# A change to a kernel

A Trainium2 kernel in raw Bass. Each change is traced through the code before it is run; then its result is given, and at the end why.

## The inputs

From the reference program:

~~~python
kernel_name = 'mk_seq_preln_d1_jaxref_r8_15c86d'
~~~

The reference program's inputs, by name, type and shape:

~~~text
L0_attn_x: float32 [32, 256, 128]
L0_attn_W_hg: float32 [384, 128]
L0_attn_b_hg: float32 [384]
L0_attn_W_out: float32 [128, 192]
L0_attn_b_out: float32 [128]
L0_attn_h0: float32 [192]
L0_ffn_ln1_g: float32 [128]
L0_ffn_ln1_b: float32 [128]
L0_ffn_ln2_g: float32 [128]
L0_ffn_ln2_b: float32 [128]
L0_ffn_Wq: float32 [128, 128]
L0_ffn_Wk: float32 [128, 128]
L0_ffn_Wv: float32 [128, 128]
L0_ffn_Wo: float32 [128, 128]
L0_ffn_Wg: float32 [128, 8]
L0_ffn_W1: float32 [8, 128, 512]
L0_ffn_b1: float32 [8, 512]
L0_ffn_W2: float32 [8, 512, 128]
L0_ffn_b2: float32 [8, 128]
~~~

## The kernel

This version passes the check below. Parts that the changes do not touch are left out, as marked.

~~~python
from contextlib import ExitStack
import numpy as np
import concourse.bass as bass
from concourse import mybir
ALU = mybir.AluOpType
ACT = mybir.ActivationFunctionType
AX = mybir.AxisListType
F32 = mybir.dt.float32
F16 = mybir.dt.float16
I32 = mybir.dt.int32
U32 = mybir.dt.uint32
P = 128
D = 128
NB, SL = 32, 256
T = NB * SL
NT = T // P
NG = NT // 4
# ... lines 18 to 22 left out
H, DH = 16, 8
NE, F = 8, 512
FC = F // P
BS = 256
# ... lines 27 to 41 left out
C_ID = 0
# ... lines 43 to 54 left out
def layer_kernel(nc, x, w_hg, b_hg, w_out, b_out, h0, g1, be1, g2, be2, wq, wk, wv, wo, wg, w1, b1,
# ... lines 56 to 62 left out
    with ctx:
# ... lines 64 to 67 left out
        bank = [ctx.enter_context(nc.psum_tensor(f"bank{k}", [P, 512], F32)) for k in range(8)]
        cst = sb("cst", [P, C_END])
        ident = cst[:, C_ID:C_ID + P]
# ... lines 71 to 78 left out
        Z = sb("Z", [P, NT, D])
        zflat = Z[:, :, :].rearrange("p n d -> p (n d)")
# ... lines 81 to 94 left out
        wos = sb("wos", [P, D])
# ... lines 96 to 102 left out
        VA = [sb(f"VA{s}", [P, 16, 64]) for s in range(2)]
# ... lines 104 to 137 left out
        CNT = view(SL)
# ... lines 139 to 166 left out
        gat = [Z, MH]
# ... lines 168 to 174 left out
        more_in = sem("more_in")
# ... lines 176 to 211 left out
        z_act = sem("z_act")
        z_pool = sem("z_pool")
# ... lines 214 to 235 left out
        cn_ready = sem("cn_ready")
        cnt_done = sem("cnt_done")
        cnt_ready = sem("cnt_ready")
        wo_done = sem("wo_done")
        x3_ready = sem("x3_ready")
# ... lines 241 to 250 left out
        lg_read = sem("lg_read")
# ... lines 252 to 258 left out
        lg_done = sem("lg_done")
# ... lines 260 to 271 left out
        b1_added = sem("b1_added")
# ... lines 273 to 280 left out
        gat_in = [sem(f"gat_in{k}") for k in range(1 + NG - GRP0[1])]
# ... lines 282 to 293 left out
        def group_at(b):
            j, g = divmod(b, 4)
            return 2 * j + g if b >= 0 and g < 2 and j < LAST else None
# ... lines 297 to 328 left out
        def _(sp):
            def load_x(j):
                sp.dma_start(octet(X, j), x_tok[:, 8 * j:8 * j + 8, :]).then_inc(x_in[j], 16)
            def par(dst, src):
                sp.dma_start(dst, src, allow_slow_non_contiguous=True).then_inc(params_in, 16)
            def per_channel(h, col, src):
                for c, lo, hi, u, at_ in ((0, 0, 64, 0, 0), (1, 64, 96, 0, 0), (1, 0, 32, 1, 32), (2, 32, 96, 1, 0)):
                    par(col[64 * h + at_:64 * h + at_ + hi - lo, :, c:c + 1], src[lo:hi, u::2])
            def more(dst, src):
                sp.dma_start(dst, src).then_inc(more_in, 16)
# ... lines 339 to 344 left out
            for k, src in enumerate((wq, wk, wv)):
                sp.dma_start(w3_in[:, k, :], src).then_inc(qkv_in, 16)
# ... lines 347 to 357 left out
            for k, src in enumerate((g1, be1, g2, be2)):
                par(aff[:, k:k + 1], src)
            par(wos[:, :], wo)
# ... lines 361 to 384 left out
            for i in range(NG):
# ... lines 386 to 431 left out
            for i in range(NG):
                sp.wait_ge(comb, i + 1)
                sp.dma_start(out_tok[:, 4 * i:4 * i + 4, :], ob[i % 2]).then_inc(o_out[i % 2], 16)
            for s in range(2):
                sp.wait_ge(o_out[s], 16 * NG // 2)
        @block.gpsimd
        def _(pool):
# ... lines 439 to 443 left out
            def scaled(dst, src, j, n, t):
                return nc.gpsimd.tensor_scalar(dst, src, rr[j % 2][:, n, t:t + 1], nmr[j % 2][:, n, t:t + 1],
                                               ALU.mult, ALU.add)
# ... lines 447 to 503 left out
            nc.gpsimd.tensor_copy(id16[:, :], ident).then_inc(id_ready, 1)
# ... lines 505 to 511 left out
            def power3(j):
                if j >= 2:
                    pool.wait_ge(z_act, 2 * j - 2)
                    pool.wait_ge(z_pool, 2 * j - 2)
# ... lines 516 to 525 left out
            def zed(i):
                j, k = i // 2, 4 * (i % 2) + 3
                scaled(Z[:, 4 * i + 3, :], X[:, 4 * i + 3, :], j, 0, k).then_inc(z_pool, 1)
# ... lines 529 to 541 left out
            def expand(b):
# ... lines 543 to 545 left out
                src = V32[:, 2 * b:2 * b + 2, :].rearrange("p k (h e d) -> p (k h) e d", e=2, d=DH)
                dst = VA[b % 2][:, :, :].rearrange("p a c -> p (a c)")
                for gg in range(2):
                    last = nc.gpsimd.tensor_copy(
                        VA[b % 2][:, :, 48 * gg:48 * gg + DH], src[:, :, gg, :])
                    last.then_inc(va_ready, 1)
            def split_weight(k):
                e, src = k % NE, wst[k % 2][:, :]
                if k < NE:
                    whi, wlo = w1h[:, e, :], w1l[:, e, :]
                else:
                    src = src.rearrange("p (c d) -> p c d", d=D)
                    whi, wlo = w2p[:, e, :, 0, :], w2p[:, e, :, 1, :]
                pool.wait_ge(wst_in[k % 2], 16 * (k // 2 + 1))
                if k < NE:
                    pool.wait_ge(b1_done, k + 1)
                    nc.gpsimd.tensor_scalar(src, src, aff[:, 2:3], 1.0, ALU.mult, ALU.mult).then_inc(w1_own, 1)
                    pool.wait_ge(w1_own, k + 1)
                nc.gpsimd.tensor_copy(whi, src).then_inc(wsplit, 1)
                pool.wait_ge(wsplit, 2 * k + 1)
                nc.gpsimd.tensor_tensor(wlo, src, whi, ALU.subtract).then_inc(wsplit, 1)
# ... lines 567 to 571 left out
            def moments5(j):
# ... lines 573 to 576 left out
                small5(T_, ssum[:, :], mom[:, :, 1], mom[:, :, 4], ALU.add)
                small5(T_, sdif[:, :], mom[:, :, 1], mom[:, :, 4], ALU.subtract)
                small5(T_, sm2[:, :], mom[:, :, 2], mom[:, :, 5], ALU.add)
                pool.wait_ge(ln5_own, 7 * j + 3)
                small5(S_, mean[0][:, :], ssum[:, :], 0.5, 0.0, ALU.mult, ALU.add)
                small5(T_, sq[:, :], sdif[:, :], sdif[:, :], ALU.mult)
                pool.wait_ge(ln5_own, 7 * j + 5)
                small5(S_, sq[:, :], sq[:, :], D / 4.0, 0.0, ALU.mult, ALU.add)
                pool.wait_ge(ln5_own, 7 * j + 6)
                small5(T_, sq[:, :], sm2[:, :], sq[:, :], ALU.add)
                pool.wait_ge(ln5_own, 7 * j + 7)
                S_(vv[0][:, 0, :], sq[:, :], 1.0 / D, EPS, ALU.mult, ALU.add).then_inc(norm5, 1)
                pool.wait_ge(norm5, j + 1)
                T_(rr[0][:, 0, :], vv[0][:, 0, :], mhalf[:, 0, :], ALU.pow).then_inc(rs5, 1)
            def normed5(j, g):
# ... lines 592 to 595 left out
                for t in range(4 * g, 4 * g + 4):
                    last = nc.gpsimd.tensor_scalar(xh[j % 2][:, t, :], Z[:, 8 * j + t, :], mean[0][:, t:t + 1],
# ... lines 598 to 607 left out
            def base(j):
                nc.gpsimd.tensor_tensor(octet(X, j), octet(X, j), octet(Z, j), ALU.add).then_inc(base_ready, 1)
# ... lines 610 to 675 left out
        def _(act):
            def copy(dst, src):
                return nc.scalar.activation(dst, src, ACT.Copy)
# ... lines 679 to 686 left out
            def hi1(j):
                act.wait_ge(tp1, j + 1)
                for h in range(2):
                    last = copy(HTS[:, 0, 1024 * j + 512 * h:1024 * j + 512 * h + 512], bank[4 + 2 * (j % 2) + h][:, :])
                last.then_inc(xt_hi, 1)
            act.wait_ge(zero_ready, 1)
            for s in range(2, 4):
                qk = QK[s][:, :, :, :].rearrange("p g c t -> p (g c t)")
                for k in range(4):
                    last = copy(qk[:, 512 * k:512 * k + 512], zero)
# ... lines 697 to 703 left out
            copy(bqkv[:, :], bank[3][:, 0:3]).then_inc(b3_ready, 1)
# ... lines 705 to 718 left out
            def zed(i):
                j = i // 2
                act.wait_ge(nmr3, j + 1)
                for t in range(3):
                    k = 4 * (i % 2) + t
                    last = nc.scalar.activation(Z[:, 4 * i + t, :], X[:, 4 * i + t, :], ACT.Identity,
                                                bias=nmr[j % 2][:, 0, k:k + 1], scale=rr[j % 2][:, 0, k:k + 1])
                last.then_inc(z_act, 1)
            def hi3(i):
                act.wait_ge(tp3, i + 1)
                if i >= 2:
                    act.wait_ge(qkv_done, i - 1)
                copy(htg[i % 2][:, 0, :], bank[6 + i % 2][:, :]).then_inc(ht_hi, 1)
            def parts3(i):
                s = i % 2
                act.wait_ge(qkv_done, i + 1)
                if i >= 2:
                    act.wait_ge(hl_out[s], 16 * (i // 2))
                for c in range(2):
                    last = nc.scalar.activation(hl[s][:, :, 2 * c, :],
                                                bank[3 * s + c][:, :].rearrange("p (b t) -> p b t", b=2),
                                                ACT.Identity, bias=bqkv[:, c:c + 1])
                last.then_inc(hi_ready, 1)
                copy(V32[:, 4 * i:4 * i + 4, :], bank[3 * s + 2][:, :].rearrange("p (n d) -> p n d", d=D))\
                    .then_inc(v3_ready, 1)
            act.wait_ge(scan_done, 2 * NCH * NO)
            for i in range(NG + 1):
                if i < NG:
                    zed(i)
                    hi3(i)
                if i >= 1:
                    parts3(i - 1)
            def exp_step(t):
                act.wait_ge(st_done, t + 1)
                if t >= 8:
                    act.wait_ge(pv_done, t // 4 - 1)
                nc.scalar.activation(PT[t % 8], bank[3 + t % 2][:, :], ACT.Exp, scale=DH ** -0.5)\
                    .then_inc(exp_done, 1)
            def max_evac(n):
                act.wait_ge(nmt_done, n + 1)
                if n >= 2:
                    act.wait_ge(nmt_in[(n - 2) % 4], 16 * ((n - 2) // 4 + 1))
                nc.scalar.activation(nmt[n % 2], bank[7][0:H, 0:SL], ACT.Copy, scale=1.0 / MUL)\
                    .then_inc(nmt_ready, 1)
            def ctx_evac(b):
                act.wait_ge(pv_done, 4 * b + 4)
                if b:
                    act.wait_ge(ctt_done, b)
                copy(CT, bank[5][:, :].rearrange("p (a t) -> p a t", a=2)).then_inc(ct_ready, 1)
# ... lines 768 to 773 stand in the diff
                    act.wait_ge(lg_done, k)
                nc.scalar.activation(MT, bank[6][:, :], ACT.Identity, bias=aff[:, 3:4], scale=aff[:, 2:3])\
                    .then_inc(mt_ready, 1)
            def exp_gate(part):
                act.wait_ge(dif_ready, part + 1)
                n = TILE0[part + 1] - TILE0[part]
                nc.scalar.activation(w_2[:, 0:n], dif[:, 0:n], ACT.Exp).then_inc(exp6, 1)
            for s in range(2):
                act.wait_ge(hl_out[s], 16 * NG // 2)
            max_evac(0)
            for b in range(NB + 1):
                for c in range(16):
                    if b < NB:
                        exp_step(16 * b + c)
                    if c == 1 and group_at(b - 7) is not None:
                        mt_evac(group_at(b - 7))
                    for part in range(NP - 1):
                        if c == 2 and b == ROUTE[part] + 2:
                            exp_gate(part)
                    if b > 0 and c == 2:
                        ctx_evac(b - 1)
                    if b + 1 < NB and c == 9:
# ... lines 796 to 801 stand in the diff
                e = act.value_load(blke[0:1, bass.ds(b, 1)], min_val=0, max_val=NE - 1)
                act.wait_ge(up_done, b + 1)
                used(act, gl_ready, b - 1)
                for c in range(FC):
                    last = nc.scalar.activation(G32[s][:, BS * c:BS * c + BS],
                                                bank[2 + 2 * s + c // 2][:, BS * (c % 2):BS * (c % 2) + BS],
                                                ACT.Gelu_apprx_tanh, bias=b1s[:, bass.ds(e * FC + c, 1)])
                last.then_inc(gelu_done, 1)
                used(act, down_done, b - 3)
                act.wait_ge(gelu_done, b + 1)
                copy(GH[q][:, 0:2 * BS], G32[s][:, 0:2 * BS]).then_inc(gh_act, 1)
            def experts(b, q):
                if exists(b + 2):
                    gelu(b + 2, (q + 2) % 4)
            def normed_last():
                act.wait_ge(nmr5, 1)
                act.wait_ge(tp5, 2 * LAST - 2)
                act.wait_ge(mh_ready, LAST - 1)
                for t in range(4):
                    last = nc.scalar.activation(xh[LAST % 2][:, t, :], Z[:, 8 * LAST + t, :], ACT.Identity,
                                                bias=nmr[1][:, 0, t:t + 1], scale=rr[1][:, 0, t:t + 1])
                last.then_inc(xh5a, 1)
            def mt_last():
                for g in range(2):
                    act.wait_ge(tp5, 2 * LAST + g + 1)
                    nc.scalar.activation(MT_last[g], bank[g][:, :], ACT.Identity, bias=aff[:, 3:4],
                                         scale=aff[:, 2:3]).then_inc(mt_ready, 1)
            def hi_last():
                act.wait_ge(xh5a, 1)
                act.wait_ge(xh5d, 1)
                copy(octet(MHL, LAST)[:, :, 0:D], xh[LAST % 2][:, :, :]).then_inc(hi5_ready, 1)
            experts(-2, 2)
            experts(-1, 3)
            normed_last()
            experts(0, 0)
            mt_last()
            experts(1, 1)
            hi_last()
            blocks(act, 2, experts, next_part=lambda p: act.wait_ge(tab_ready, p + 1))
            exp_gate(NP - 1)
        @block.vector
        def _(dve):
# ... lines 844 to 848 left out
            def settled():
                dve.wait_ge(dve_own, count[0])
            def stats(j, buf):
# ... lines 852 to 854 left out
                settled()
            def moments(j, done, second=False):
                s = j % 2
                V.tensor_tensor(ssum[:, :], mom[:, :, 1], mom[:, :, 4], ALU.add)
                V.tensor_tensor(sdif[:, :], mom[:, :, 1], mom[:, :, 4], ALU.subtract)
                own(V.tensor_tensor(sm2[:, :], mom[:, :, 2], mom[:, :, 5], ALU.add))
                settled()
                V.tensor_scalar(mean[s][:, :], ssum[:, :], 0.5, None, ALU.mult)
                own(V.scalar_tensor_tensor(sq[:, :], sdif[:, :], D / 4.0, sdif[:, :], ALU.mult, ALU.mult))
                settled()
                own(V.tensor_tensor(sq[:, :], sm2[:, :], sq[:, :], ALU.add))
                settled()
                if second:
                    V.tensor_scalar(vv[s][:, 1, :], sq[:, :], (1.0 + EPS) / D, EPS * EPS, ALU.mult, ALU.add)
                V.tensor_scalar(vv[s][:, 0, :], sq[:, :], 1.0 / D, EPS, ALU.mult, ALU.add).then_inc(done, 1)
# ... lines 870 to 880 left out
            def lo1(j):
                dve.wait_ge(xt_hi, j + 1)
                for h in range(2):
                    t = slice(1024 * j + 512 * h, 1024 * j + 512 * h + 512)
                    last = V.scalar_tensor_tensor(HTS[:, 1, t], HTS[:, 0, t], -1.0, bank[4 + 2 * (j % 2) + h][:, :],
                                                  ALU.mult, ALU.add)
# ... lines 887 to 889 left out
            for j in range(NO):
# ... lines 891 to 895 left out
                if j == NO - 2:
                    dve.wait_ge(params_in, 16 * NPAR)
                    V.tensor_scalar(bh2[:, 0, :], bhg[:, 0, :], 0.5, None, ALU.add)
# ... lines 899 to 903 left out
            own(V.scalar_tensor_tensor(h0g[:, :], h0s[:, :], 0.5, h0g[:, :], ALU.add, ALU.max))
            settled()
            def values(u):
                s, c = u % 3, u % NCH
                dve.wait_ge(sig_h, u + 1)
                V.scalar_tensor_tensor(gv[s], bank[2 * (u % 2)][:, :], bh2[:, 0, c:c + 1], sh[s], ALU.add, ALU.max)\
# ... lines 910 to 915 left out
            def scans(u):
# ... lines 917 to 920 left out
                for b in range(2):
                    t = slice(SL * b, SL * b + SL)
                    V.tensor_tensor_scan(ot[j % 2][:, c, t], ag[s][:, t], zg[s][:, t], h0g[:, c:c + 1],
                                         ALU.mult, ALU.add).then_inc(scan_done, 1)
            def add_y(j):
                dve.wait_ge(y_done, j + 1)
                for h in range(2):
                    x = tiles(X, 2 * j + h)
                    V.tensor_tensor(x, bank[6 - 2 * (j % 2) + h][:, :].rearrange("p (n d) -> p n d", d=D),
                                    x, ALU.add).then_inc(x1_ready, 1)
# ... lines 931 to 946 left out
            add_y(NO - 2)
            moments3(1)
            add_y(NO - 1)
            def lo3(i):
                dve.wait_ge(ht_hi, i + 1)
                V.scalar_tensor_tensor(htg[i % 2][:, 1, :], htg[i % 2][:, 0, :], -1.0, bank[6 + i % 2][:, :],
                                       ALU.mult, ALU.add).then_inc(ht_lo, 1)
            def parts3(i):
                s = i % 2
                dve.wait_ge(hi_ready, i + 1)
                for c in range(2):
                    last = V.scalar_tensor_tensor(hl[s][:, :, 2 * c + 1, :],
                                                  bank[3 * s + c][:, :].rearrange("p (b t) -> p b t", b=2),
                                                  bqkv[:, c:c + 1], hl[s][:, :, 2 * c, :], ALU.add, ALU.subtract)
                last.then_inc(lo_ready, 1)
            for j in range(NO):
                if j >= 2:
                    dve.wait_ge(z_pool, 2 * j - 2)
                if j >= 1:
                    offsets(j, rs3, nmr3, 2)
                    lo3(2 * j - 1)
                if 1 <= j < NO - 1:
                    moments3(j + 1)
                if j >= 1:
                    parts3(2 * j - 2)
                lo3(2 * j)
                if j >= 1:
                    parts3(2 * j - 1)
            lo3(NG - 1)
            parts3(NG - 2)
            parts3(NG - 1)
            def max_chunk(u):
                n, g, j = u // 16, u // 4 % 4, u % 4
                dve.wait_ge(s_done, u + 1)
                if u % 16 == 0 and n >= 2:
                    dve.wait_ge(nmt_done, n - 1)
                V.tensor_reduce(nmax[n % 2][:, :, 4 * j + g],
                                bank[u % 3][:, :].rearrange("p (q t) -> p q t", q=2),
                                AX.X, ALU.max, negate=True).then_inc(max_done, 1)
            def b1_add(k):
                dve.wait_ge(b1_done, k + 1)
# ... lines 988 to 1007 stand in the diff
                    if j:
                        dve.wait_ge(norm5, j)
                last = V.bn_stats(mom[:, t, :], Z[:, 8 * j + t, :])
                if t == 7:
                    last.then_inc(st5, 1)
            def read_logits(k):
                dve.wait_ge(lg_done, k + 1)
                part = part_of(4 * k)
                g = k - GRP0[part]
                V.tensor_copy(lgs[part][:, 4 * NE * g:4 * NE * g + 4 * NE], bank[7][:, 288:288 + 4 * NE])\
# ... lines 1018 to 1024 stand in the diff
                return v.rearrange("p (e n) -> p e n", e=NE)
            def route(part):
                nt, nb = TILE0[part + 1] - TILE0[part], TAB0[part + 1] - TAB0[part]
                lg, ohs = lgs[part], lgs[part]
                key_, oh1_, oh2_, l2_, cum_ = (v[:, 0:NE * nt] for v in (key, oh1, oh2, l2, cum))
                dst, prd = l2_, key_
                m1, m2, r1, r2, w_1, w_2, dif_, d1f, d2f = (v[:, 0:nt] for v in by_token)
                of_tiles = slice(TILE0[part], TILE0[part + 1])
                of_blocks = slice(TAB0[part], TAB0[part + 1])
                sums = bank[1][:, 0:2 * NE] if part == NP - 1 else bank[7][:, 320:320 + 2 * NE]
                def over_e(v):
                    return v[:, :, None].broadcast_to([P, nt, NE])
                keys = cst[:, None, C_KEY:C_KEY + NE].broadcast_to([P, nt, NE])
                if part < NP - 1:
                    dve.wait_ge(lg_read, GRP0[part + 1])
                dve.wait_ge(ones_ready, 1)
                dve.wait_ge(more_in, 48)
# ... lines 1042 to 1099 stand in the diff
                    step(V.tensor_tensor(off, before, free, ALU.add))
# ... lines 1101 to 1134 stand in the diff
                    if q == 0:
                        yield
                last.then_inc(idx_ready, 1)
                yield
                ends = (endb[0:1, 0:NE], endb[0:1, :], endl[0:1, :])[part]
                ne = 3 * NE if part == 1 else NE
                past = blkc[:, 0:nb * ne].rearrange("p (b e) -> p b e", e=ne)
# ... lines 1142 to 1152 stand in the diff
                    V.tensor_scalar(blke[:, of_blocks], blkf[:, 0:nb], float(NE - 1), None, ALU.min)\
                        .then_inc(tab_ready, 1)
                yield
# ... lines 1156 to 1161 stand in the diff
                for done in (idx_ready, tab_ready, route_done):
                    dve.wait_ge(done, part + 1)
                yield
            routes = [route(part) for part in range(NP - 1)]
            for u in range(LEAD):
# ... lines 1167 to 1174 stand in the diff
                        if 16 * r0 + 14 <= 16 * b + c < 16 * r0 + 30 or 16 * r0 + 38 <= 16 * b + c < 16 * r0 + 79:
                            next(rest, None)
                            if 16 * b + c + LEAD >= 16 * NB:
                                next(rest, None)
                    if b == NB and c < 6:
                        if c == 0:
# ... lines 1181 to 1194 stand in the diff
            def split(b, q):
                dve.wait_ge(gelu_done, b + 1)
                used(dve, down_done, b - 3)
                V.tensor_copy(GH[q][:, 2 * BS:], G32[q % 2][:, 2 * BS:]).then_inc(gh_own, 1)
                dve.wait_ge(gh_act, b + 1)
                dve.wait_ge(gh_own, b + 1)
                V.tensor_tensor(GL[q], G32[q % 2], GH[q], ALU.subtract).then_inc(gl_ready, 1)
            def expert_of(b):
                return dve.value_load(blke[0:1, bass.ds(b, 1)], min_val=0, max_val=NE - 1)
            def y_out(b, s, e=None):
                if e is None:
                    e = expert_of(b)
                dve.wait_ge(down_done, b + 1)
                used(dve, yb_out[s], 8 * (b - s))
                parts = bank[6 + s][:, :].rearrange("p (h k d) -> p h k d", h=2, k=2)
                bias = b2b[:, bass.ds(e, 1), :].broadcast_to([P, 2, D])
                V.tensor_tensor(YB[s], parts[:, :, 1, :], bias, ALU.add).then_inc(y_own, 1)
                dve.wait_ge(y_own, b + 1)
                V.tensor_tensor(YB[s], parts[:, :, 0, :], YB[s], ALU.add).then_inc(yb_ready, 1)
            def experts(b, q):
                if exists(b - 1):
                    y_out(b - 1, (q + 1) % 2)
                if exists(b + 2):
                    split(b + 2, (q + 2) % 4)
            def offsets_last():
                s = LAST % 2
                dve.wait_ge(rs_last, 1)
                V.scalar_tensor_tensor(nmr[s][:, 0, :], mean[s][:, :], -1.0, rr[s][:, 0, :], ALU.mult, ALU.mult)\
                    .then_inc(nmr5, 1)
                dve.wait_ge(tp5, 2 * LAST - 2)
                dve.wait_ge(mh_ready, LAST - 1)
                for t in range(4, 8):
                    last = V.tensor_scalar(xh[s][:, t, :], Z[:, 8 * LAST + t, :], mean[s][:, t:t + 1],
                                           rr[s][:, 0, t:t + 1], ALU.subtract, ALU.mult)
                last.then_inc(xh5d, 1)
# ... lines 1230 to 1235 stand in the diff
                last = V.bn_stats(mom[:, t, :], Z[:, 8 * LAST + t, :])
            own(last)
            settled()
            moments(LAST, norm_last)
            rest = route(NP - 1)
            e = None
            for b in range(-2, 16):
                if b >= 1:
                    y_out(b - 1, (b - 1) % 2, e)
                if b >= 0:
                    e = expert_of(b)
                split(b + 2, (b + 2) % 4)
                if b == -2:
                    offsets_last()
                if b == 1:
                    logits_last()
                for _ in range({1: 2, 5: 5, 6: 0}.get(b, 3) if 1 <= b < 13 else 0):
                    next(rest)
            y_out(15, 1, e)
            split(18, 2)
            for b in range(17, 20):
                experts(b, b % 4)
            blocks(dve, 20, experts, begin=5)
            y_out(NBLK - 1, (NBLK - 1) % 2)
            for _ in rest:
                pass
            dve.wait_ge(base_ready, NO)
            for i in range(NG):
                if i < GRP0[1]:
                    dve.wait_ge(gat_in[0], 32 * HN)
                else:
                    dve.wait_ge(gat_in[1 + i - GRP0[1]], 32 * 4)
                used(dve, comb, i)
                for t in range(4):
                    n = 4 * i + t
                    last = V.scalar_tensor_tensor(cmb[:, t, :], gat[0][:, n, :], wts[:, 0, n:n + 1],
                                                  X[:, n, :], ALU.mult, ALU.add)
                last.then_inc(cmb_own, 1)
                if i >= 2:
                    dve.wait_ge(o_out[i % 2], 16 * (i // 2))
                dve.wait_ge(cmb_own, i + 1)
                for t in range(4):
                    n = 4 * i + t
                    last = V.scalar_tensor_tensor(ob[i % 2][:, t, :], gat[1][:, n, :], wts[:, 1, n:n + 1],
                                                  cmb[:, t, :], ALU.mult, ALU.add)
                last.then_inc(comb, 1)
        @block.tensor
        def _(pe):
            def mm(dst, lhsT, rhs, start=True, stop=True):
                return nc.tensor.matmul(dst, lhsT, rhs, start=start, stop=stop)
            def transposes(bk, src, t0):
                for t in range(4):
                    last = nc.tensor.transpose(bk[:, P * t:P * t + P], src[:, t0 + t, :], ident)
# ... lines 1289 to 1299 left out
            for c in range(3):
                last = mm(bank[3][:, c:c + 1], w3[:, c, :], aff[:, 1:2])
# ... lines 1302 to 1305 left out
            def hidden_gate(u, k):
# ... lines 1307 to 1315 left out
                for n, (wp, xp) in enumerate(((0, 0), (0, 1), (1, 0))):
                    for h in range(2):
                        last = mm(bank[2 * s + k][HK * h:HK * h + HK, :], whg[:, wp, w],
# ... lines 1319 to 1321 left out
            def y_piece(j, t):
# ... lines 1323 to 1327 left out
                for c in range(-1, NCH):
                    for h in range(2):
                        r = slice(HK * h, HK * h + HK)
                        dst = bank[6 - 2 * (j % 2) + h][:, d]
                        if c < 0:
                            last = mm(dst, ones16[r, :], bo16[r, 0, :], stop=False)
                        else:
                            last = mm(dst, ot[j % 2][r, c, d], wout[r, c, :], start=False, stop=c == NCH - 1)
# ... lines 1336 to 1349 left out
            def qkv(i):
# ... lines 1351 to 1356 left out
                for c in range(2):
                    for n, (w, xp) in enumerate(pairs):
                        mm(bank[3 * s + c][:, :], w[:, c, :], htg[s][:, xp, :], start=n == 0, stop=n == 2)
                for t in range(4):
                    for n, (w, xp) in enumerate(pairs):
                        last = mm(bank[3 * s + 2][:, P * t:P * t + P], htg[s][:, xp, P * t:P * t + P], w[:, 2, :],
# ... lines 1363 to 1365 left out
            pe.wait_ge(x1_ready, NG - 2)
            pe.wait_ge(scan_done, 2 * NCH * NO)
            for i in range(NG + 1):
                if i < NG:
                    tp3_step(i)
                if i == 2:
                    pe.wait_ge(x1_ready, NG)
                if i >= 1:
                    qkv(i - 1)
            def st_half(t, kt):
                n, g, j = t // 16, t // 4 % 4, t % 4
                k = QK[n % 4][32 * j:32 * j + 32, g, :, :]
                return mm(bank[3 + t % 2][:, SL * kt:SL * kt + SL], k[:, 1, P * kt:P * kt + P], k[:, 0, :])
            def s_half(u, qt):
                n, g, j = u // 16, u // 4 % 4, u % 4
                k = QK[n % 4][32 * j:32 * j + 31, g, :, :]
                return mm(bank[u % 3][:, SL * qt:SL * qt + SL], k[:, 0, P * qt:P * qt + P], k[:, 1, :])
# ... lines 1383 to 1408 left out
            def warm(t):
# ... lines 1410 to 1412 left out
                for qt in range(2):
                    mm(bank[u % 3][:, SL * qt:SL * qt + SL], k[:, 0, P * qt:P * qt + P], k[:, 1, :])
            def pv(G):
# ... lines 1416 to 1421 left out
                        pe.wait_ge(ct_ready, b)
                for kt in range(2):
                    for j in range(4):
                        c = 64 * (8 * kt + 4 * gp + j) + 32 * gg
                        last = mm(bank[5][32 * j:32 * j + 32, SL * gp:SL * gp + SL],
                                  VA[b % 2][:, 8 * kt + 4 * gp + j, 32 * gg:32 * gg + 32],
                                  PT[(4 * G + j) % 8][:, SL * kt:SL * kt + SL],
                                  start=gg == 0 and kt == 0, stop=gg == 1 and kt == 1)
                last.then_inc(pv_done, 1)
            def max_t(n):
                pe.wait_ge(max_done, 16 * n + 16)
                if n > 0:
                    pe.wait_ge(nmt_ready, n)
                    pe.wait_ge(x3_ready, max(n - 2, 0))
                for qt in range(2):
                    last = mm(bank[7][0:H, P * qt:P * qt + P], nmax[n % 2][:, qt, :], ident)
                last.then_inc(nmt_done, 1)
            def b1_shift(k, half):
                if half == 0:
                    pe.wait_ge(wst_in[k % 2], 16 * (k // 2 + 1))
                    pe.wait_ge(x3_ready, k + 1)
                for c in range(FC // 2 * half, FC // 2 * half + FC // 2):
                    last = mm(bank[7][:, 256 + FC * k + c:256 + FC * k + c + 1], wst[k % 2][:, P * c:P * c + P],
                              aff[:, 3:4])
                if half == 1:
                    last.then_inc(b1_done, 1)
            def ctx_t(b):
                pe.wait_ge(ct_ready, b + 1)
                if b:
                    pe.wait_ge(cnt_ready, b)
                for qt in range(2):
                    for gp in range(2):
                        last = nc.tensor.transpose(bank[6][:, SL * qt + P * gp:SL * qt + P * gp + P],
                                                   CT[:, gp, P * qt:P * qt + P], ident)
                last.then_inc(ctt_done, 1)
            def ctx_n(b):
                pe.wait_ge(cn_ready, b + 1)
                for qt in range(2):
                    last = nc.tensor.transpose(bank[6][:, P * qt:P * qt + P], CN[:, qt, :], ident)
                last.then_inc(cnt_done, 1)
            def ctx_o(b, more):
                pe.wait_ge(cnt_ready, b + 1)
# ... lines 1464 to 1470 stand in the diff
                pe.wait_ge(xh5, k + 1)
                transposes(bank[6], xh[j % 2], 4 * g).then_inc(tp5, 1)
            def logits(k, dst, mt, tiles=range(4)):
                if tiles[0] == 0:
                    pe.wait_ge(mt_ready, k + 1)
                for t in tiles:
                    last = mm(dst[:, NE * t:NE * t + NE], mt[:, P * t:P * t + P], wgs[:, :])
                if tiles[-1] == 3:
                    last.then_inc(lg_done, 1)
            def counts(part, dst):
                pe.wait_ge(tot_ready, part + 1)
                mm(dst[:, 0:NE], ones[:, 0:P], tot)
                mm(dst[:, NE:2 * NE], cst[:, C_TRI:C_TRI + P], tot).then_inc(cnt_sum, 1)
            pe.wait_ge(lo_ready, NG - 1)
            pe.wait_ge(v3_ready, NG - 1)
            for u in range(LEAD):
                scores(0, u, False, True)
                if u == 17:
# ... lines 1489 to 1494 stand in the diff
                return w[:, bass.ds(e, 1), P * c:P * c + P].rearrange("p a f -> p (a f)")
            def up(b, q, e):
                for c in range(FC):
                    dst = bank[2 + 2 * (q % 2) + c // 2][:, BS * (c % 2):BS * (c % 2) + BS]
                    mm(dst, up_part(w1h, e, c), XT[q][:, 0, :], stop=False)
                    yield
                    mm(dst, up_part(w1h, e, c), XT[q][:, 1, :], start=False, stop=False)
                    yield
                    last = mm(dst, up_part(w1l, e, c), XT[q][:, 0, :], start=False)
                    if c < FC - 1:
                        yield
                last.then_inc(up_done, 1)
                yield
            def down(b, q, e):
                for h in range(2):
                    dst = bank[6 + q % 2][:, 2 * P * h:2 * P * h + 2 * P]
                    for c in range(FC):
                        x = slice(BS * c + P * h, BS * c + P * h + P)
                        w = w2p[:, bass.ds(e, 1), c, :, :].rearrange("p a k d -> p (a k d)")
                        mm(dst, GH[q][:, x], w, start=c == 0, stop=False)
                        yield
                        w = w2p[:, bass.ds(e, 1), c, 0, :].rearrange("p a d -> p (a d)")
                        last = mm(dst[:, 0:P], GL[q][:, x], w, start=False, stop=c == FC - 1)
                        if h == 0 or c < FC - 1:
                            yield
                last.then_inc(down_done, 1)
                yield
            known = {}
            def experts(b):
                q, u, qu = b % 4, b + 3, (b + 3) % 4
                for x in (u, b):
                    if exists(x) and x not in known:
                        known[x] = expert_of(x)
                ups, downs = [], []
                if exists(u):
                    pe.wait_ge(xt_in[qu], 4 * (u - qu) + 16)
                    used(pe, gelu_done, u - 1)
                    ups = up(u, qu, known[u])
                if exists(b):
                    pe.wait_ge(gl_ready, b + 1)
                    used(pe, yb_ready, b - 1)
# ... lines 1536 to 1545 left out
            for t in range(16 * NB + 16):
# ... lines 1547 to 1553 left out
                if c == 0:
                    if 0 < b <= NB:
                        pe.wait_ge(x3_ready, b - 1)
                    if 3 <= b < 3 + NE:
                        pe.wait_ge(b1_added, b - 2)
# ... lines 1559 to 1561 left out
                    if group_at(b - 7) is not None:
                        tp5_group(group_at(b - 7))
                if c == 4:
# ... lines 1565 to 1567 left out
                    if group_at(b - 7) is not None:
                        pe.wait_ge(lg_read, group_at(b - 7))
                        logits(group_at(b - 7), bank[7][:, 288:288 + 4 * NE], MT, range(2))
# ... lines 1571 to 1579 left out
                if c == 12:
                    if b > 0:
                        ctx_o(b - 1, b + 1 < NB)
                    if group_at(b - 7) is not None:
                        logits(group_at(b - 7), bank[7][:, 288:288 + 4 * NE], MT, range(2, 4))
# ... lines 1585 to 1591 left out
            pe.wait_ge(x3_ready, NB)
# ... lines 1593 to 1642 left out
~~~

## The check

Each version is built for the chip and then run in the instruction-level simulator with its race detector on. The run must end, and the outputs must be finite and agree with the reference within bounds. A version can fail by a data race, a semaphore race, a deadlock, NaN or inf, wrong values, a read of memory that it has not written, or a refusal by the build. The simulator fills memory that was never written with NaN and refuses most reads of bytes that still belong to an earlier tile.

## Change 1, to the kernel above

~~~diff
--- before.py
+++ after.py
@@ -768,6 +768,10 @@
             def cnt_evac(b):
                 act.wait_ge(cnt_done, b + 1)
                 nc.scalar.activation(CNT, bank[6][:, 0:SL], ACT.Identity, bias=bqkv[:, 2:3]).then_inc(cnt_ready, 1)
+            def x3_evac(b):
+                act.wait_ge(wo_done, b + 1)
+                copy(Z[:, 2 * b:2 * b + 2, :], bank[7][:, 0:2 * D].rearrange("p (n d) -> p n d", d=D))\
+                    .then_inc(x3_ready, 1)
             def mt_evac(k):
                 act.wait_ge(tp5, k + 1)
                 if k:
@@ -796,6 +800,8 @@
                         max_evac(b + 1)
                     if b > 0 and c == 10:
                         cnt_evac(b - 1)
+                    if b > 0 and c == 13:
+                        x3_evac(b - 1)
             act.wait_ge(tab_ready, 1)
             def gelu(b, q):
                 s = q % 2
@@ -988,20 +994,19 @@
                 dve.wait_ge(more_in, 48)
                 V.tensor_tensor(b1s[:, FC * k:FC * k + FC], b1s[:, FC * k:FC * k + FC],
                                 bank[7][:, 256 + FC * k:256 + FC * k + FC], ALU.add).then_inc(b1_added, 1)
-            def ctx_norm(b):
+            def ctx_rden(b):
                 dve.wait_ge(ctt_done, b + 1)
                 src = bank[6][:, :].rearrange("p (t h r) -> p t h r", t=2, r=16)
+                if b:
+                    dve.wait_ge(cn_ready, b)
                 V.reciprocal(rden, src[:, :, :, DH]).then_inc(den_ready, 1)
+            def ctx_norm(b):
+                src = bank[6][:, :].rearrange("p (t h r) -> p t h r", t=2, r=16)
                 dve.wait_ge(den_ready, b + 1)
                 if b:
                     dve.wait_ge(cnt_done, b)
                 V.tensor_tensor(CN.rearrange("p t (h d) -> p t h d", d=DH), src[:, :, :, 0:DH],
                                 rden[:, :, :, None].broadcast_to([P, 2, H, DH]), ALU.mult).then_inc(cn_ready, 1)
-            def ctx_add(b):
-                dve.wait_ge(wo_done, b + 1)
-                z2 = Z[:, 2 * b:2 * b + 2, :]
-                V.tensor_tensor(z2, bank[7][:, 0:2 * D].rearrange("p (n d) -> p n d", d=D), z2, ALU.add)\
-                    .then_inc(x3_ready, 1)
             def stat5(j, t):
                 if t == 0:
                     dve.wait_ge(x3_ready, 4 * j + 4)
@@ -1018,7 +1023,6 @@
                     .then_inc(lg_read, 1)
             def step(ins):
                 own(ins)
-                settled()
             def by_tile(v):
                 return v.rearrange("p (n e) -> p n e", e=NE)
             def by_expert(v):
@@ -1042,58 +1046,70 @@
                 for src, oh, m, r in ((lg, oh1_, m1, r1), (l2_, oh2_, m2, r2)):
                     step(V.tensor_reduce(m, by_tile(src), AX.X, ALU.max))
                     yield
+                    settled()
                     step(V.tensor_tensor(by_tile(key_), by_tile(src), over_e(m), ALU.is_equal))
                     yield
                     step(V.tensor_tensor(by_tile(key_), by_tile(key_), keys, ALU.mult))
                     yield
+                    settled()
                     step(V.tensor_reduce(r, by_tile(key_), AX.X, ALU.max))
                     yield
                     step(V.tensor_tensor(by_tile(oh), by_tile(key_), over_e(r), ALU.is_equal))
                     yield
+                    settled()
                     if src is lg:
                         step(V.scalar_tensor_tensor(l2_, oh1_, -BIG, lg, ALU.mult, ALU.add))
                         yield
+                        settled()
                 V.tensor_tensor(dif_, m2, m1, ALU.subtract).then_inc(dif_ready, 1)
                 yield
                 step(V.tensor_tensor(by_expert(ohs).rearrange("p e n -> p n e"), by_tile(oh1_), by_tile(oh2_), ALU.add))
                 yield
+                settled()
                 V.tensor_reduce(tot, by_expert(ohs), AX.X, ALU.add).then_inc(tot_ready, 1)
                 yield
                 step(V.tensor_tensor_scan(cum_, ones[:, 0:1].broadcast_to([P, NE * nt]), ohs, 0.0, ALU.mult, ALU.add))
                 yield
+                settled()
                 step(V.tensor_tensor(cum_, cum_, ohs, ALU.subtract))
                 yield
                 dve.wait_ge(cnt_sum, part + 1)
                 V.tensor_copy(cnts, sums).then_inc(cnt_read, 1)
+                yield
                 dve.wait_ge(cnt_read, part + 1)
-                yield
                 number, before = cnts[:, 0:NE], cnts[:, NE:2 * NE]
                 ns = 2 * NE if part == 0 else NE
                 ends = (endb[:, 0:2 * NE], endb[:, 2 * NE:], endl)[part]
                 if part == 0:
                     step(V.tensor_copy(cntn[:, NE:], number))
                     yield
+                    settled()
                 if part == 1:
                     step(V.tensor_tensor(over, number, room, ALU.subtract))
                     yield
+                    settled()
                     step(V.tensor_scalar(over, over, 0.0, None, ALU.max))
                     yield
                     number = over
                 step(V.tensor_scalar(cntn[:, 0:NE], number, float(BS - 1), None, ALU.add))
                 yield
+                settled()
                 step(V.tensor_scalar(cntn[:, 0:ns], cntn[:, 0:ns], BS.bit_length() - 1, None, ALU.logical_shift_right))
                 yield
                 if part == 0:
                     step(V.tensor_copy(full, cntn[:, 0:NE]))
                     step(V.tensor_copy(nblk[:, 0:NE], cntn[:, NE:]))
                     yield
+                    settled()
                     step(V.tensor_tensor(nblk[:, NE:], full, nblk[:, 0:NE], ALU.subtract))
                 else:
                     step(V.tensor_copy(nblk[:, 0:NE], cntn[:, 0:NE]))
                 yield
+                settled()
                 start = (0.0, endb[:, 2 * NE - 1:2 * NE], float(BLK0[NP - 1]))[part]
                 step(V.tensor_tensor_scan(ends, ones[:, 0:ns], nblk[:, 0:ns], start, ALU.mult, ALU.add))
                 yield
+                settled()
                 step(V.tensor_tensor(begs[:, 0:ns], ends, nblk[:, 0:ns], ALU.subtract))
                 yield
                 if part == 1:
@@ -1101,34 +1117,41 @@
                 else:
                     step(V.scalar_tensor_tensor(off, begs[:, 0:NE], float(BS), before, ALU.mult, ALU.add))
                 yield
+                settled()
                 step(V.tensor_tensor(off, off, by_expert(cum_)[:, :, 0], ALU.subtract))
                 yield
                 step(V.tensor_tensor(by_expert(dst), by_expert(cum_), off[:, :, None].broadcast_to([P, NE, nt]), ALU.add))
                 yield
+                settled()
                 if part < NP - 1:
                     if part == 0:
                         step(V.tensor_scalar(rows, ends, float(BS), None, ALU.mult))
                         yield
+                        settled()
                     limit = rows[:, NE * part:NE * part + NE]
                     after = begs[:, NE:] if part == 0 else begs[:, 0:NE]
                     step(V.scalar_tensor_tensor(shift, after, float(BS), limit, ALU.mult, ALU.subtract))
                     yield
+                    settled()
                     step(V.tensor_tensor(by_expert(prd), by_expert(dst), limit[:, :, None].broadcast_to([P, NE, nt]),
                                          ALU.is_ge))
                     yield
                     step(V.tensor_tensor(by_expert(prd), by_expert(prd), shift[:, :, None].broadcast_to([P, NE, nt]),
                                          ALU.mult))
                     yield
+                    settled()
                     step(V.tensor_tensor(dst, dst, prd, ALU.add))
                     yield
                 if part == 0:
                     step(V.scalar_tensor_tensor(room, full, float(BS), number, ALU.mult, ALU.subtract))
                     yield
+                    settled()
                     step(V.tensor_tensor(free, rows[:, NE:], room, ALU.subtract))
                     yield
                 for q, (oh, df) in enumerate(((oh1_, d1f), (oh2_, d2f))):
                     step(V.tensor_tensor(by_tile(prd), by_tile(oh), by_expert(dst).rearrange("p e n -> p n e"), ALU.mult))
                     yield
+                    settled()
                     step(V.tensor_reduce(df, by_tile(prd), AX.X, ALU.add))
                     yield
                     last = V.tensor_copy(idx[:, q, of_tiles], df)
@@ -1142,11 +1165,13 @@
                 step(V.tensor_tensor(past, blkn[:, of_blocks, None].broadcast_to([1, nb, ne]),
                                      ends[:, None, :].broadcast_to([1, nb, ne]), ALU.is_ge))
                 yield
+                settled()
                 step(V.tensor_reduce(blkf[:, 0:nb], past, AX.X, ALU.add))
                 yield
                 if part == 1:
                     step(V.tensor_copy(blki[:, 0:nb], blkf[:, 0:nb]))
                     yield
+                    settled()
                     V.tensor_scalar(blke[:, of_blocks], blki[:, 0:nb], NE - 1, None, ALU.bitwise_and)\
                         .then_inc(tab_ready, 1)
                 else:
@@ -1156,6 +1181,7 @@
                 dve.wait_ge(exp6, part + 1)
                 step(V.tensor_scalar(w_1, w_2, 1.0, None, ALU.add))
                 yield
+                settled()
                 step(V.reciprocal(wts[:, 0, of_tiles], w_1))
                 yield
                 V.tensor_tensor(wts[:, 1, of_tiles], w_2, wts[:, 0, of_tiles], ALU.mult).then_inc(route_done, 1)
@@ -1167,8 +1193,12 @@
                 max_chunk(u)
             for b in range(NB + 1):
                 for c in range(16):
+                    if b > 0 and c == 5:
+                        ctx_rden(b - 1)
                     if 16 * b + c + LEAD < 16 * NB:
                         max_chunk(16 * b + c + LEAD)
+                    if b > 0 and c == 5:
+                        ctx_norm(b - 1)
                     if stats_at(b) is not None and c < 8:
                         stat5(stats_at(b), c)
                     for r0, rest in zip(ROUTE, routes):
@@ -1181,14 +1211,10 @@
                             dve.wait_ge(x3_ready, NB - 1)
                             dve.wait_ge(norm5, LAST)
                         V.bn_stats(mom[:, c, :], Z[:, 8 * LAST + c, :])
-                    if b > 0 and c == 5:
-                        ctx_norm(b - 1)
                     if c == 13 and group_at(b - 7) is not None:
                         read_logits(group_at(b - 7))
                     if c == 13 and 2 <= b < 2 + NE:
                         b1_add(b - 2)
-                    if b > 0 and c == 13:
-                        ctx_add(b - 1)
             for rest in routes:
                 for _ in rest:
                     pass
@@ -1230,6 +1256,7 @@
             def logits_last():
                 dve.wait_ge(lg_done, 2 * NO)
                 step(V.tensor_copy(lgs[NP - 1][:, -8 * NE:], bank[0][:, 0:8 * NE]))
+                settled()
                 dve.wait_ge(lg_read, 2 * LAST)
             dve.wait_ge(x3_ready, NB)
             for t in range(6, 8):
@@ -1464,7 +1491,9 @@
                 if more:
                     pe.wait_ge(nmt_ready, b + 3)
                 for qt in range(2):
-                    last = mm(bank[7][:, P * qt:P * qt + P], CNT[:, P * qt:P * qt + P], wos[:, :])
+                    dst = bank[7][:, P * qt:P * qt + P]
+                    mm(dst, ident, Z[:, 2 * b + qt, :], stop=False)
+                    last = mm(dst, CNT[:, P * qt:P * qt + P], wos[:, :], start=False)
                 last.then_inc(wo_done, 1)
             def tp5_group(k):
                 j, g = divmod(k, 2)
@@ -1489,6 +1518,8 @@
                     max_t(0)
             pe.wait_ge(lo_ready, NG)
             pe.wait_ge(v3_ready, NG)
+            pe.wait_ge(z_act, NG)
+            pe.wait_ge(z_pool, NG)
             def expert_of(b):
                 return pe.value_load(blke[0:1, bass.ds(b, 1)], min_val=0, max_val=NE - 1)
             def up_part(w, e, c):
~~~

### Trace

1. The diff, in order.
- ACT gains `x3_evac(b)`: waits `wo_done`, copies `bank[7][:, 0:2*D]` into `Z[:, 2b:2b+2, :]`, increments `x3_ready`. It is called at c == 13.
- DVE `ctx_norm` is split into `ctx_rden` (with a new wait on `cn_ready`) and `ctx_norm`. `ctx_add` goes, with its wait on `wo_done`.
- `step` loses `settled()`. Explicit `settled()` calls are placed in `route` after some yields, and in `logits_last`.
- The `cnt_read` wait moves past a yield.
- The DVE main loop puts `ctx_rden`, `max_chunk`, `ctx_norm` at c == 5 and drops `ctx_add` at c == 13.
- PE `ctx_o` adds `mm(dst, ident, Z[:, 2*b+qt, :], stop=False)` before the `CNT`/`wos` matmul.
- PE waits `z_act >= NG` and `z_pool >= NG` before the main phase.

2. The new matmul's operands: `ident` is fp32 [128,128] and `Z[:, n, :]` is [128,128] of tokens by channels, so `ident.T @ Z` gives Z unchanged. The other product adds the projection. Both are fp32 and PSUM takes fp32. Is the Z residual written in time? `zed` increments `z_act` once per group on ACT (tiles 0 to 2) and `z_pool` once per group on Pool (tile 3). NG increments of each cover all tiles, and PE now waits on both. This closes.

3. Does accumulation in bank 7 survive? In `ctx_o`, for each qt the starting matmul and its partner are adjacent on PE. The PSUM page says a starting matmul clears the bits of the whole bank, but no other start falls between the two, so the pair adds correctly. qt=1's start clears qt=0's bits, not its data. This closes.

4. Is the write of Z by ACT ordered after PE's read of Z? `wo_done` rides on the last matmul of `ctx_o(b)`, and matmuls complete in program order, so `act.wait_ge(wo_done, b + 1)` covers both reads. Later consumers (`stat5` by `x3_ready, 4*j+4`, `bn_stats` by `NB-1` and `NB`) count one increment per b as before. This closes on the count.

5. `ctx_rden`: the first trip, b=0, waits `ctt_done >= 1`, writes `rden`, increments `den_ready`. `ctx_norm(0)` waits `den_ready >= 1`. At b=1, `cn_ready >= 1` orders the overwrite of `rden` after its last reader. A `max_chunk` sits between, waiting `s_done`. At DVE slot c == 5 of block b it waits for chunk `16*b+5+LEAD`; in the old order the same chunk came before the whole `ctx_norm`, so nothing new can block the earlier `ctx_rden`. No cycle is seen.

6. Bank 7 now has a different reader. Which accesses touch bank 7 near c == 12 and 13? On PE at c == 12: `ctx_o(b - 1, ...)`, then, if `group_at(b - 7)` is a group, `logits(..., bank[7][:, 288:...], MT, range(2, 4))`. In that call `tiles[0]` is 2, so `mt_ready` is not waited for and the matmuls follow `ctx_o` with no wait.
At b=7, `group_at(0)` gives 2*0+0 = 0. So PE finishes `ctx_o(6)`, increments `wo_done` to 7, and at once writes columns 304 to 319 of bank 7 on 128 partitions.
ACT's `x3_evac(6)` waits only `wo_done >= 7` and then reads columns 0 to 255 of bank 7 on 128 partitions.

7. Is there anything that orders the two? In the old code DVE ran `read_logits(group_at(b - 7))` at c == 13 before `ctx_add(b - 1)`. `read_logits` waits `lg_done >= k+1`, set by the last of those PE matmuls, so the DVE read of columns 0 to 255 came after PE's writes. ACT has no such wait: `x3_evac` contains `wo_done` alone. The preceding ACT waits at c == 10 (`cnt_done`) and in `exp_step` concern earlier work: `st_done` for t = 16b+13 may come after PE's c == 12 work or not. PE's emission of scores runs at places left out, so no order can be claimed there. If a score matmul for t = 16b+13 was issued before c == 12, nothing holds ACT back.

8. A second reader settles it independently of that point. After `lg_done`, DVE reads columns 288 to 319 in `read_logits(0)` while ACT reads columns 0 to 255 in `x3_evac(6)`. Both are released by PE semaphores and neither waits for the other. The Trainium skill's PSUM page says two different engines on one bank and quadrant collide even for reads against reads and at disjoint columns. Similarly, at b=2 `b1_add(0)` reads column 256 onward of bank 7 on DVE, while `x3_evac(1)` reads bank 7 on ACT. Formerly both were DVE instructions in one queue. So at b = 2 to 9 and at logits blocks there are unordered cross-engine bank accesses; whether `b1_done` falls in time with `wo_done` depends on lines left out, but no semaphore joins the readers.

9. The `route` waits. After `is_equal` into `key_` comes `yield`, then `step(... by_tile(key_), keys, ALU.mult)` with no `settled()`: a read after write on DVE. `reduce r` followed by `is_equal ... over_e(r)` likewise has none. More of the kind: `begs` into `off`, `off` into `dst`, `df` into `idx`, `wts[:, 0]` into `wts[:, 1]`, and in part 1 `dst` into the transposed product.

10. Could something between the yields order them? In the main loop a `max_chunk` usually runs between two `next` calls; it carries waits on `s_done` and `nmt_done`, not on `dve_own`. Near the end there are two `next(rest, None)` in a row, and the last part takes up to three or five `next(rest)` in a row, so the pair is adjacent. The Vector page states that a same-engine read after write without a semaphore is not safe, and measured stale reads when two such ops are consecutive. The remaining `settled()` calls come one step too late for these pairs: the one after `mult` covers `is_equal` only after `mult` has read `key_`.

11. Values and other ends. The math of `route` and the residual is unchanged, shapes hold, and `logits_last` keeps its wait. `x3_ready` still rises by one per block, now from one engine, so no mixed incrementers appear. PE waits `x3_ready >= b-1` at c == 0; ACT reaches `x3_evac(b-1)` after `exp_step(16b+13)`. Whether that is deadlocked would need PE's score lead, but PE's `ctx_o` at c == 12 precedes and only block b+1's wait at c == 0 asks for b increments; no cycle is shown.

12. Weighing: the unsynchronised DVE read-after-write pairs in `route` are present on every schedule, since no semaphore stands between writer and reader. The bank 7 overlap of ACT's `x3_evac` with DVE's reads lacks ordering as well. Both belong to the same class. NaN, deadlock and wrong values have no support in the printed lines. The forecast is a data race, with some doubt over how strictly the detector treats neighbours on one engine.

Verdict before the run: it fails with a data race (chance of passing: 21 in 100).

### Result

The version failed with a data race.

~~~text
PsumBankConflict: PSUM bank conflict (core 0): Activation READ(bank7) and the earlier DVE READ(bank7) both use PSUM bank 7, partitions 0-31, and nothing orders them: the earlier instruction is DVE instruction #528 and engine Activation is only synchronized with DVE instructions through #524.
Prior Instruction I-6831 : DVE TensorTensor wait:S[more_in]>=48 out=[dt.float32@b1s_set:[[32, 128], [1, 4]]] in=[dt.float32@b1s_set:[[32, 128], [1, 4]], dt.float32@bank7_set+256:[[512, 128], [1, 4]]] op=AluOpType.add  update:S[b1_added]++1
Current Instruction I-2874 : ACT Activation wait:S[wo_done]>=2 out=[dt.float32@Z_set+256:[[8192, 128], [1, 256]]] in=[dt.float32@bank7_set:[[512, 128], [1, 256]], 0, 1, 0] func=ActivationFunctionType.Copy  update:S[x3_ready]++1
~~~

## Trying a fix

Step 8 names this pair. In block 2 the Activation copy of `x3_evac(1)` holds only `wo_done >= 2` and reads `bank7`, while DVE #528, `b1_add(0)`, reads its column 256. Moving the evacuation from DVE to ACT removed queue order. ACT needs `b1_added` and `lg_read`; the unguarded pairs of steps 9 and 10 need `settled()` at each resumption.

~~~diff
--- before.py
+++ after.py
@@ -771,4 +771,8 @@
             def x3_evac(b):
                 act.wait_ge(wo_done, b + 1)
+                if 1 <= b <= NE:
+                    act.wait_ge(b1_added, b)
+                if group_at(b - 6) is not None:
+                    act.wait_ge(lg_read, group_at(b - 6) + 1)
                 copy(Z[:, 2 * b:2 * b + 2, :], bank[7][:, 0:2 * D].rearrange("p (n d) -> p n d", d=D))\
                     .then_inc(x3_ready, 1)
@@ -1204,6 +1208,8 @@
                     for r0, rest in zip(ROUTE, routes):
                         if 16 * r0 + 14 <= 16 * b + c < 16 * r0 + 30 or 16 * r0 + 38 <= 16 * b + c < 16 * r0 + 79:
+                            settled()
                             next(rest, None)
                             if 16 * b + c + LEAD >= 16 * NB:
+                                settled()
                                 next(rest, None)
                     if b == NB and c < 6:
@@ -1217,6 +1223,7 @@
                         b1_add(b - 2)
             for rest in routes:
+                settled()
                 for _ in rest:
-                    pass
+                    settled()
             def split(b, q):
                 dve.wait_ge(gelu_done, b + 1)
@@ -1278,4 +1285,5 @@
                     logits_last()
                 for _ in range({1: 2, 5: 5, 6: 0}.get(b, 3) if 1 <= b < 13 else 0):
+                    settled()
                     next(rest)
             y_out(15, 1, e)
@@ -1285,6 +1293,7 @@
             blocks(dve, 20, experts, begin=5)
             y_out(NBLK - 1, (NBLK - 1) % 2)
+            settled()
             for _ in rest:
-                pass
+                settled()
             dve.wait_ge(base_ready, NO)
             for i in range(NG):
~~~

`x3_evac(b)` now follows the DVE reads of its block, for `b1_add(b - 1)` and `group_at(b - 6)`. `lg_read` also covers the late PE logits, and `x3_ready` again implies that DVE has finished. Each resumption of `route` waits for earlier `step` writes. The risk is a cycle, since ACT can stall at slot 13; DVE there likely needs only scores whose exponentials ACT has already issued. Faults in unseen lines remain possible. Chance of passing: 77 in 100.

The patched version passed the check.

The run confirms that the wait on `b1_added` closes the reported pair, and that it and the wait on `lg_read`, which orders the logits blocks, bring no deadlock; it was not run on a chip. The overlap of `x3_evac` with those DVE reads is given up. "need `settled()` at each resumption" is false: after `cum_` minus `ohs`, the copy into `cnts` needs none. That order is more than needed, and no run tested it alone. The `cnts` copy also reads `bank[7]`, and its order rests on left-out lines. The forecast's "likely" guessed at such lines.

## Why change 1 failed

The columns differ, but the PSUM page's rule is by bank and quadrant, reads against reads included. Before the change `b1_add(b - 2)` and `ctx_add(b - 1)` were both DVE instructions at c == 13, so one in-order queue kept them apart. The moved read waits only on `wo_done`, a PE semaphore, and what that carries of DVE's progress stops short of `b1_add(0)`: the message has Activation synchronized through #524 only, and the read is #528.

A chip would be harmed whenever the reads overlap: the page says `PSUM_COLLISION`, status 1004 and mostly wrong data.

The trace in hindsight. The forecast was right. Step 8 found the fault, and its range of blocks, 2 to 9, recounts from `2 <= b < 2 + NE`; step 12 puts the DVE pairs first.

Step 11 is false in "only block b+1's wait at c == 0 asks for b increments": `b1_shift` also has `pe.wait_ge(x3_ready, k + 1)` and `max_t` has `max(n - 2, 0)`. Where those are called with a wait on `x3_ready` is left out (the printed `max_t(0)` has none).

The results do not test the DVE read-after-write pairs of steps 9 and 10: the first run stopped at another fault, and the patched version guards them all together with the bank 7 repair. Step 12 also drops step 10's limit: the stale reads that the Vector page measured are of adjacent instructions, and one DVE instruction in between removed them. The logits overlap of steps 6 to 8 was not reported either; in the patched version the `lg_read` wait orders `x3_evac` after both `read_logits` and PE's logits, since `read_logits` waits `lg_done`. Step 7's doubt about score order rests on left-out lines.

To carry over. When a PSUM read moves from one engine to another, list every other access to that bank in the same quadrants, other columns and plain reads included, that the old engine's queue kept apart, and for each one now on a different engine look for a semaphore, or a chain of them, that orders the pair.
